# A change to a kernel

A Trainium2 kernel in raw Bass. Each change is traced through the code before it is run; then its result is given, and at the end why.

## The inputs

From the reference program:

~~~python
kernel_name = 'mk_recurrent_d2_jaxref_r8_923da4'
~~~

The reference program's inputs, by name, type and shape:

~~~text
L0_attn_x: float32 [16, 256, 128]
L0_attn_conv_w: float32 [128, 1, 4]
L0_attn_conv_b: float32 [128]
L0_attn_W_r: float32 [128, 128]
L0_attn_b_r: float32 [128]
L0_attn_W_i: float32 [128, 128]
L0_attn_b_i: float32 [128]
L0_attn_log_a: float32 [128]
L0_attn_W_out: float32 [128, 128]
L0_attn_gamma: float32 [128]
L0_ffn_ln1_g: float32 [128]
L0_ffn_ln1_b: float32 [128]
L0_ffn_w_qkv: float32 [128, 384]
L0_ffn_b_qkv: float32 [384]
L0_ffn_w_o: float32 [128, 128]
L0_ffn_b_o: float32 [128]
L0_ffn_ln2_g: float32 [128]
L0_ffn_ln2_b: float32 [128]
L0_ffn_gate_w: float32 [128, 8]
L0_ffn_gate_b: float32 [8]
L0_ffn_W1: float32 [8, 128, 512]
L0_ffn_b1: float32 [8, 512]
L0_ffn_W2: float32 [8, 512, 128]
L0_ffn_b2: float32 [8, 128]
L1_attn_qkv_w: float32 [384, 128]
L1_attn_q_norm_w: float32 [8]
L1_attn_q_norm_b: float32 [8]
L1_attn_k_norm_w: float32 [8]
L1_attn_k_norm_b: float32 [8]
L1_attn_proj_w: float32 [128, 128]
L1_attn_proj_b: float32 [128]
L1_ffn_w_gate: float32 [352, 128]
L1_ffn_w_up: float32 [352, 128]
L1_ffn_w_down: float32 [128, 352]
~~~

## The kernel

This version passes the check below. Parts that the changes do not touch are left out, as marked.

~~~python
from contextlib import ExitStack
import numpy as np
import concourse.bass as bass
from concourse import mybir
F32 = mybir.dt.float32
BF16 = mybir.dt.bfloat16
I32 = mybir.dt.int32
ALU = mybir.AluOpType
ACT = mybir.ActivationFunctionType
AX = mybir.AxisListType
P = 128
D = 128
H = 16
DK = D // H
L = 256
TILE = 128
NT = 4
GROUP = NT * TILE
SEQS = GROUP // L
E = 8
DFF = 512
FC = DFF // P
I2 = 352
BLK = 16
NB_X = D // BLK
NB_H = I2 // BLK
JT = 4
HG = H // JT
SLOTS = 6
MAX_ROW = 96
VW = DK + 1
EPS = 1e-5
RMS_EPS = 1e-6
SCALE = float(DK) ** -0.5
SLOT_OF = (0, 3, 5)
STORES = 6
K_CHUNKS = ((0, 128), (128, 128), (256, 96))
VECS = ["conv_w0", "conv_w1", "conv_w2", "conv_w3", "conv_b", "b_r", "b_i", "log_a", "ln1_g", "ln1_b",
        "b_q", "b_k", "ln2_g", "ln2_b", "qn_w", "qn_b", "kn_w", "kn_b"]
VEC = {n: i for i, n in enumerate(VECS)}
NVEC = len(VECS)
MATS = ["W_r", "W_i", "W_out", "wq", "wk", "wv", "wo", "q1", "k1", "v1", "proj"]
MAT = {n: i for i, n in enumerate(MATS)}
ROWS_BC = ["b_v", "b_o", "gamma", "proj_b"]
ROWI = {n: i for i, n in enumerate(ROWS_BC)}
class Steps:
    def __init__(self, eng, sem, start=0):
        self.eng, self.sem, self.base, self.n = eng, sem, start, 0
    def turn(self, base):
        self.base, self.n = base, 0
    def mark(self, ins):
        self.n += 1
        ins.then_inc(self.sem, 1)
    def sync(self):
        self.eng.wait_ge(self.sem, self.base + self.n)
    def link(self, ins):
        self.mark(ins)
        self.sync()
def tiles(g, n=NT):
    return bass.ds(g * NT, n)
def bc_last(t, n, w):
    return t[:, 0:n].unsqueeze(2).broadcast_to([P, n, w])
class Shared:
    def __init__(self, nc):
        self.nc = nc
        self.count = 0
    def name(self, name):
        self.count += 1
        return f"{name}_{self.count}"
    def sem(self, name):
        return self.nc.alloc_semaphore(self.name(name))
    def sb(self, ctx, name, shape, dt=F32):
        return ctx.enter_context(self.nc.sbuf_tensor(self.name(name), shape, dt))
    def ps(self, ctx, name, shape, dt=F32):
        return ctx.enter_context(self.nc.psum_tensor(self.name(name), shape, dt))
    def v(self, name):
        i = VEC[name]
        return self.vec[:, i:i + 1]
    def m(self, name):
        return self.mat[:, MAT[name], :]
    def rowbc(self, name, n):
        return self.row[:, ROWI[name], :].unsqueeze(1).broadcast_to([P, n, D])
def build(nc, x, vecs, b1v, mats, w1, w2, b2, gate_w, rows, gate_b, w4, consts, out):
    with ExitStack() as top:
        S = Shared(nc)
        T = x.shape[0]
        S.NG, S.NSEQ, S.NTILE, S.out = T // GROUP, T // L, T // TILE, out
        S.q_scr = [nc.dram_tensor(f"q_scratch{l}", [SLOTS, DK, H, T], BF16).ap() for l in range(2)]
        S.k_scr = [nc.dram_tensor(f"k_scratch{l}", [SLOTS, DK, H, T], BF16).ap() for l in range(2)]
# ... lines 90 to 132 left out
def by_block(t):
    return t.rearrange("p (b k) -> p b k", k=BLK)
def fp4_largest(dve, src, nblk, amax):
    return dve.tensor_reduce(amax[:, 0:nblk], by_block(src), AX.X, ALU.max, apply_absolute_value=True)
def fp4_prepare(dve, st, src, nblk, w, m, amax, rs, meanwhile={}):
    def after(step, ins=None):
        if ins is not None:
            st.mark(ins)
        if step in meanwhile:
            meanwhile[step]()
        st.sync()
# ... lines 144 to 152 left out
def fp4_round(eng, st, w, m, meanwhile=lambda: None):
    st.mark(eng.tensor_tensor(w, w, m, ALU.add))
    meanwhile()
    st.sync()
    return eng.tensor_tensor(w, w, m, ALU.subtract)
def fp4_value(eng, w, nblk, amax, q):
    return eng.tensor_tensor(by_block(q), by_block(w), bc_last(amax, nblk, BLK), ALU.mult)
def phase_setup(S, x, vecs, b1v, mats, w1, w2, b2, gate_w, rows, gate_b, w4, cst, consts):
    nc = S.nc
    NW = 6 * P + I2
    NWB = NW // BLK
    N_LOADS = 9
# ... lines 165 to 180 left out
        def _(sp):
            sp.dma_start(w4_sb[:], w4).then_inc(S.w4_in, 16)
            sp.dma_start(cst[:], consts[0:P, :].rearrange("p (i n) -> p i n", n=P)).then_inc(S.w_in, 16)
            sp.dma_start(S.x_all[:], x.rearrange("(t p) c -> p t c", p=P)).then_inc(S.x_in, 16)
            sp.wait_ge(S.w_in, 16 * N_LOADS)
            sp.wait_ge(S.x_in, 16)
            sp.dma_start(S.w1_sb[:], w1).then_inc(S.moe_in, 16)
            sp.dma_start(S.w2_sb[:], w2).then_inc(S.moe_in, 16)
        @block.scalar
        def _(act):
            def bcast(ap, n):
                return ap.rearrange("(o n) -> o n", o=1).broadcast_to([P, n])
# ... lines 193 to 218 left out
        def _(pool):
            pool.memset(S.m_half[:], -0.5).then_inc(pool_done, 1)
            pool.memset(S.eps_c[:], EPS).then_inc(pool_done, 1)
            pool.memset(S.quarter[:], 0.25).then_inc(pool_done, 1)
            pool.memset(S.one[:], 1.0).then_inc(pool_done, 1)
            pool.memset(S.v_all[:], 1.0).then_inc(pool_done, 1)
            for u in range(2):
                pool.memset(S.qs[u][:], 0.0).then_inc(pool_done, 1)
            pool.wait_ge(pool_done, 7)
            for u in range(2):
                pool.memset(S.ks[u][MAX_ROW:P], 1.0).then_inc(pool_done, 1)
        @block.vector
        def _(dve):
            st = Steps(dve, steps_dve)
            for u in range(2):
                dve.memset(S.ks[u][0:MAX_ROW], 0.0).then_inc(operands_set, 1)
            dve.wait_ge(S.w4_in, 16)
            st.mark(fp4_largest(dve, w4_sb[:], NWB, amax))
            st.link(fp4_prepare(dve, st, w4_sb[:], NWB, w4n[:], w4m[:], amax, rsc))
            st.link(fp4_round(dve, st, w4n[:], w4m[:]))
            fp4_value(dve, w4n[:], NWB, amax, w4q[:]).then_inc(w4_ready, 1)
            dve.wait_ge(exp_ready, 1)
            st.link(dve.tensor_scalar(lna[:, 1:2], lna[:, 0:1], 1.0, None, ALU.add))
            dve.reciprocal(lna[:, 2:3], lna[:, 1:2]).then_inc(base_ready, 1)
# ... lines 243 to 256 left out
def norm_stats(dve, st, src, stats, mv, ve, eps, stats_ready):
    for n in range(NT):
        last = dve.bn_stats(stats[:, n, :], src(n))
    st.link(last)
    dve.sem_inc(stats_ready, 1)
    for n in range(NT):
        last = dve.bn_aggr(mv[:, n, :], stats[:, n, :])
    st.link(last)
    return dve.tensor_scalar(ve[:, 0:NT], mv[:, :, 1], eps, None, ALU.add)
def pipeline(eng, ng, turn):
    turn(-1, 1, True, False, False)
    turn(0, 0, True, True, False)
    if ng > 2:
        with eng.Fori(0, (ng - 2) // 2) as pair:
            turn(pair * 2 + 1, 1, True, True, True)
            turn(pair * 2 + 2, 0, True, True, True)
    turn(ng - 1, 1, False, True, True)
    turn(ng, 0, False, False, True)
def store_all_parts(sp, S, layer, parts, ready, stored):
    def store(g, u):
        cols = bass.ds(g * GROUP, GROUP)
        for part in range(3):
            sp.wait_ge(ready[part], g + 1)
            n, at = 3 - part, SLOT_OF[part]
            sp.dma_start(S.k_scr[layer][at:at + n, :, :, cols].rearrange("s d h t -> (d h) s t"),
                         parts[u][:, 1, part, :].unsqueeze(1).broadcast_to([P, n, GROUP])).then_inc(stored[u], 16)
            n, at = part + 1, SLOT_OF[2 - part]
            sp.dma_start(S.q_scr[layer][at:at + n, :, :, cols].rearrange("s d h t -> (d h) s t"),
                         parts[u][:, 0, 0:n, :]).then_inc(stored[u], 16)
# ... lines 286 to 290 left out
def parts_free(eng, stored, g, u):
    eng.wait_ge(stored[u], (g - u) * (16 * STORES // 2) + 16)
def phase_pre0(S):
    nc = S.nc
    NG = S.NG
    with ExitStack() as ctx:
# ... lines 297 to 323 left out
        def _(sp):
            for u in range(2):
                sp.sem_inc(stored[u], 16)
            store_all_parts(sp, S, 0, parts, (part1_ready, part2_ready, parts_ready), stored)
# ... lines 328 to 355 left out
        def _(dve):
            sa, sn, sbh = Steps(dve, steps_ahead), Steps(dve, steps_now), Steps(dve, steps_behind)
            PER_AHEAD, PER_NOW = 2, 3
            def convolve_and_variances(now, ahead):
                x3 = xn_t[:].rearrange("p (s t) -> p s t", t=L)
                def tap(back):
                    return dve.scalar_tensor_tensor(xc[:, :, back:], x3[:, :, :L - back],
                                                    S.v(f"conv_w{3 - back}"), xc[:, :, back:], ALU.mult, ALU.add)
# ... lines 364 to 397 left out
                                              rstd_x[:, n:n + 1], ALU.subtract, ALU.mult)
                last.then_inc(xn_ready, 1)
                dve.wait_ge(xn_ready, g + 1)
                dve.wait_ge(rstd_h_ready, g + 1)
                dve.wait_ge(hn_turned, g + 1)
                for n in range(NT):
                    last = dve.tensor_scalar(hn[:, n, :], xn[:, n, :], rstd_h[:, n:n + 1], None, ALU.mult)
                last.then_inc(hn_ready, 1)
                assert sa.n == PER_AHEAD, sa.n
            def left_over(g, u):
                dve.wait_ge(part1_ready, g + 1)
                dve.wait_ge(parts_ready, g)
                for i, (ps, bias) in enumerate(((p_q, "b_q"), (p_k, "b_k"))):
                    last = dve.scalar_tensor_tensor(rest[:, i, :], ps[:], S.v(bias), parts[u][:, i, 0, :],
                                                     ALU.add, ALU.subtract)
                last.then_inc(rest_ready, 1)
            def keep_v(g):
                for n in range(NT):
                    last = dve.tensor_tensor(S.v_all[:, bass.ds(g * NT + n, 1), :, 0:DK],
                                              p_v[:, n * D:(n + 1) * D].rearrange("p (h d) -> p h d", d=DK),
                                              S.row[:, ROWI["b_v"], :].rearrange("p (h d) -> p h d", d=DK), ALU.add)
                last.then_inc(v_kept, 1)
            def gate(g):
                dve.wait_ge(a2_ready, g + 1)
                dve.tensor_scalar(a2[:], a2[:], 1.0, None, ALU.min).then_inc(clip_ready, 1)
                dve.scalar_tensor_tensor(gi[:], ti[:], 1.0, xc[:].rearrange("p s t -> p (s t)"), ALU.add, ALU.mult
                                         ).then_inc(gated, 1)
                assert sn.n == PER_NOW, sn.n
            def scale_input(g):
                sbh.turn(g)
                dve.wait_ge(gated, g + 2)
                dve.wait_ge(sc_ready, g + 1)
                sbh.mark(dve.tensor_tensor(gi[:], gi[:], sc[:], ALU.mult))
            def scan(g):
                sbh.sync()
                dve.wait_ge(s_done, g + 1)
                for s in range(SEQS):
                    cols = slice(s * L, (s + 1) * L)
                    last = dve.tensor_tensor_scan(hs[:, cols], a[:, cols], gi[:, cols], 0.0, ALU.mult, ALU.add)
                last.then_inc(hs_ready, 1)
            def mean_squares(g):
                dve.wait_ge(ss_ready, g + 1)
                dve.tensor_scalar(ms[:], ssq[:], 1.0 / D, RMS_EPS, ALU.mult, ALU.add).then_inc(ms_ready, 1)
            def keep_s(g):
                dve.wait_ge(rms_ready, g + 1)
                for n in range(NT):
                    last = dve.scalar_tensor_tensor(S.s_all[:, bass.ds(g * NT + n, 1), :],
                                                      p_s[:, n * D:(n + 1) * D], rms[:, n:n + 1],
                                                      S.row[:, ROWI["gamma"], :], ALU.mult, ALU.mult)
                last.then_inc(s_kept, 1)
            def turn(t, u, ahead, now, behind):
                convolve_and_variances(t if now else None, t + 1 if ahead else None)
                if behind:
                    scale_input(t - 1)
                if now:
                    left_over(t, u)
                if behind:
                    scan(t - 1)
                if now:
                    keep_v(t)
                if ahead:
                    norms(t + 1)
                if behind:
                    mean_squares(t - 1)
                if now:
                    gate(t)
                if behind:
                    keep_s(t - 1)
            for free in (s_kept, v_kept, conv_ready, gated, hs_ready, rest_ready):
                dve.sem_inc(free, 1)
            pipeline(dve, NG, turn)
        @block.scalar
        def _(act):
            st = Steps(act, steps_act)
            def first_part(g, u):
                st.turn(g)
                act.wait_ge(qkv_done, g + 1)
                parts_free(act, stored, g, u)
                act.activation(parts[u][:, 0, 0, :], p_q[:], ACT.Identity, bias=S.v("b_q"))
                act.activation(parts[u][:, 1, 0, :], p_k[:], ACT.Identity, bias=S.v("b_k")
                               ).then_inc(part1_ready, 1)
            def decay(g):
                act.wait_ge(gates_done, g + 1)
                act.wait_ge(gated, g + 1)
                act.activation(tr[:], p_r[:], ACT.Tanh, bias=S.hb_r[:], scale=0.5)
                act.activation(ti[:], p_i[:], ACT.Tanh, bias=S.hb_i[:], scale=0.5).then_inc(tanh_ready, 1)
                act.wait_ge(tanh_ready, g + 2)
                act.wait_ge(hs_ready, g + 1)
                st.link(act.activation(a[:], tr[:], ACT.Exp, bias=S.c4[:], scale=S.c4[:]))
                act.activation(a2[:], a[:], ACT.Square).then_inc(a2_ready, 1)
            def second_part(g, u):
                act.wait_ge(rest_ready, g + 2)
                act.copy(parts[u][:, :, 1, :], rest[:]).then_inc(part2_ready, 1)
            def squares_of(g):
                act.wait_ge(s_done, g + 2)
                for n in range(NT):
                    last = act.activation(squares[:, n, :], p_s[:, n * D:(n + 1) * D], ACT.Square,
                                           accum_out=ssq[:, n:n + 1])
                last.then_inc(ss_ready, 1)
            def turned(g):
                act.wait_ge(xn_turned, g + 2)
                act.wait_ge(conv_ready, g + 1)
                act.copy(xn_t[:], p_xn[:]).then_inc(xnt_ready, 1)
                act.wait_ge(hn_turned, g + 2)
                act.activation(h1_t[:], p_hn[:], ACT.Identity, bias=S.v("ln1_b"), scale=S.v("ln1_g")
                               ).then_inc(ht_ready, 1)
            def scale(g):
                act.wait_ge(clip_ready, g + 1)
                act.activation(sc[:], a2[:], ACT.Sqrt, bias=S.quarter[:], scale=-0.25).then_inc(sc_ready, 1)
            def turn(t, u, ahead, now, behind):
                if now:
                    first_part(t, u)
                    decay(t)
                if behind:
                    squares_of(t - 1)
                if ahead:
                    turned(t + 1)
                if now:
                    scale(t)
                    second_part(t, u)
            for free in (xnt_ready, ht_ready, tanh_ready):
                act.sem_inc(free, 1)
            pipeline(act, NG, turn)
        @block.tensor
        def _(pe):
            def gates(g):
                pe.wait_ge(conv_ready, g + 2)
                pe.wait_ge(tanh_ready, g + 1)
                xcf = xc[:].rearrange("p s t -> p (s t)")
                pe.matmul(p_r[:], S.m("W_r"), xcf, start=True, stop=True)
                pe.matmul(p_i[:], S.m("W_i"), xcf, start=True, stop=True).then_inc(gates_done, 1)
            def project_s(g):
                pe.wait_ge(hs_ready, g + 2)
                pe.wait_ge(s_kept, g + 1)
                for n in range(NT):
                    last = pe.matmul(p_s[:, n * D:(n + 1) * D], hs[:, n * P:(n + 1) * P], S.m("W_out"),
                                     start=True, stop=True)
                last.then_inc(s_done, 1)
            def qkv(g):
                pe.wait_ge(xn_ready, g + 1)
                pe.wait_ge(xnt_ready, g + 1)
                for n in range(NT):
                    last = pe.transpose(p_xn[:, n * P:(n + 1) * P], xn[:, n, :], S.ident)
                last.then_inc(xn_turned, 1)
                pe.wait_ge(hn_ready, g + 1)
                pe.wait_ge(ht_ready, g + 1)
                for n in range(NT):
                    last = pe.transpose(p_hn[:, n * P:(n + 1) * P], hn[:, n, :], S.ident)
                last.then_inc(hn_turned, 1)
                pe.wait_ge(ht_ready, g + 2)
                pe.wait_ge(rest_ready, g + 1)
                pe.wait_ge(v_kept, g + 1)
                pe.matmul(p_q[:], S.m("wq"), h1_t[:], start=True, stop=True)
                pe.matmul(p_k[:], S.m("wk"), h1_t[:], start=True, stop=True)
                for n in range(NT):
                    last = pe.matmul(p_v[:, n * D:(n + 1) * D], h1_t[:, n * P:(n + 1) * P], S.m("wv"),
                                     start=True, stop=True)
                last.then_inc(qkv_done, 1)
            def turn(t, u, ahead, now, behind):
                if now:
                    gates(t)
                if behind:
                    project_s(t - 1)
                if ahead:
                    qkv(t + 1)
            for free in (xn_turned, hn_turned, s_done):
                pe.sem_inc(free, 1)
            pipeline(pe, NG, turn)
def phase_attention(S, layer):
    nc = S.nc
    NB = S.NSEQ
    HALF = H // 2
    with ExitStack() as ctx:
        sb = lambda n, shape, dt=F32: S.sb(ctx, n, shape, dt)
        sem = S.sem
        ks, qs = S.ks, S.qs
        vs = [sb(f"vs{u}", [P, 2, H, VW]) for u in range(2)]
        N_BANK, N_PR = 4, 4
        pr = [sb(f"pr{i}", [P, JT, L]) for i in range(N_PR)]
        neg_max = sb("neg_max", [P, 2, 2, HALF])
        max_rest = sb("max_rest", [P, 2, HALF])
        max_parts = [sb(f"max_parts{i}", [P, 2, 3, HALF], BF16) for i in range(2)]
        max_rows = [sb(f"max_rows{i}", [3 * HALF, L], BF16) for i in range(2)]
        o_raw = sb("o_raw", [P, HG, L])
        o_rec, o_n, o_t = sb("o_rec", [P, 2, H]), sb("o_n", [P, 2, H, DK]), sb("o_t", [P, L])
        bank = [S.ps(ctx, f"bank{i}", [P, 512]) for i in range(N_BANK)]
        score = [S.ps(ctx, f"score{i}", [P, 2, L]) for i in range(2)]
        p_o = S.ps(ctx, "p_o", [P, HG, L])
        operands_in = [[sem(f"operands_in{u}{half}") for half in range(2)] for u in range(2)]
        rows_in = [sem("rows_in0"), sem("rows_in1")]
        o_set, v_copied = sem("o_set"), sem("v_copied")
        bank_full, bank_free, pr_free = sem("bank_full"), sem("bank_free"), sem("pr_free")
        score_full, exp_done = sem("score_full"), sem("exp_done")
        steps_split, steps_norm = sem("steps_split"), sem("steps_norm")
        parts_ready = sem("max_parts")
        turn_started = sem("turn_started")
        o_moved, o_turned = sem("o_moved"), sem("o_turned")
        STEPS = 2 * HG
        block = ctx.enter_context(nc.Block())
        HALVES = 2 * STEPS
        MOVE0, MOVE1 = 5, 0
        LAG = 1
        AT = {1: ([], [("norm", 0)]), 2: ([("rows", 1)], [("norm", 1)]), 3: ([], [("norm", 2)]),
              4: ([], [("norm", 3)]), 5: ([], [("rows", 0)])}
        LATE = 1
        CARRIED = H - 2 * LATE
        def of_next(what):
            return what[0] == "max" and what[1] < CARRIED or what == ("rows", 0)
        def sequence_of(what, b):
            return b + 1 if of_next(what) else b - 1 if what[0] == "norm" else b
        def plan(s, maxima, norm):
            head = (2 * (s - LATE)) % H
            rows, rest = AT.get(s, ([], []))
            uses = [("max", head)] + rows + [("max", head + 1)] + rest
            return [x for x in uses if (maxima or not of_next(x)) and (norm or x[0] != "norm")]
        FIRST = [x for s in range(LATE, STEPS) for x in plan(s, True, False) if of_next(x)]
        SEQ0 = [x for s in range(STEPS) for x in plan(s, True, False)]
        SEQ = [x for s in range(STEPS) for x in plan(s, True, True)]
        assert 2 * len(SEQ) % N_BANK == 0
        BASE0 = len(FIRST)
        BASE1 = BASE0 + len(SEQ0)
        def base(b, kind):
            return 0 if kind == "first" else BASE0 if kind == "start" else BASE1 + (b - 1) * len(SEQ)
        def bank_of(kind, u, i):
            before = {"first": 0, "start": BASE0, "middle": BASE1 + (1 - u) * len(SEQ), "last": BASE1}[kind]
            return bank[(before + i) % N_BANK]
        def sequences(eng, seq):
            seq(0, 0, "start")
            if NB > 2:
                with eng.Fori(0, (NB - 2) // 2) as pair:
                    seq(pair * 2 + 1, 1, "middle")
                    seq(pair * 2 + 2, 0, "middle")
            seq(NB - 1, 1, "last")
        def steps(kind):
            i = 0
            for s in range(STEPS):
                uses = plan(s, kind != "last", kind != "start")
                yield s, i, uses
                i += len(uses)
        LAST = [x for s in range(STEPS) for x in plan(s, False, True)]
        USES = {"first": FIRST, "start": SEQ0, "middle": SEQ, "last": LAST}
        def left(b, kind, what):
            return base(b, kind) + USES[kind].index(what) + 1 + N_BANK
        @block.sync
        def _(sp):
            def load(b, u, half):
                cols, heads = bass.ds(b * L, L), slice(half * HALF, (half + 1) * HALF)
                for scr, dst in ((S.k_scr[layer], ks[u]), (S.q_scr[layer], qs[u])):
                    sp.dma_start(dst[0:SLOTS * DK, heads, :],
                                 scr[:, :, heads, cols].rearrange("s d h t -> (s d) h t")
                                 ).then_inc(operands_in[u][half], 16)
            def maxima_to_queries(c, u, half, ready):
                sp.wait_ge(bank_free, ready)
                sp.dma_start(qs[u][MAX_ROW:MAX_ROW + 3, half * HALF:(half + 1) * HALF, :], max_rows[half][:]
                             ).then_inc(rows_in[half], 16)
            for u in range(2):
                for half in range(2):
                    load(u, u, half)
            def follow(b, u, kind):
                sp.wait_ge(score_full, b * HALVES + HALVES // 2)
                load(b + 2, u, 0)
                maxima_to_queries(b + 1, 1 - u, 0, left(b, kind, ("rows", 0)))
                sp.wait_ge(score_full, (b + 1) * HALVES)
                load(b + 2, u, 1)
                maxima_to_queries(b + 1, 1 - u, 1, left(b + 1, "middle", ("rows", 1)))
            maxima_to_queries(0, 0, 0, left(0, "first", ("rows", 0)))
            maxima_to_queries(0, 0, 1, left(0, "start", ("rows", 1)))
            follow(0, 0, "start")
            if NB > 4:
                with sp.Fori(0, (NB - 4) // 2) as pair:
                    follow(pair * 2 + 1, 1, "middle")
                    follow(pair * 2 + 2, 0, "middle")
            follow(NB - 3, 1, "middle")
            maxima_to_queries(NB - 1, 1, 0, left(NB - 2, "middle", ("rows", 0)))
            maxima_to_queries(NB - 1, 1, 1, left(NB - 1, "last", ("rows", 1)))
            for half in range(2):
                sp.wait_ge(rows_in[half], 16 * NB)
        @block.gpsimd
        def _(pool):
            def copy_v(b, u):
                pool.tensor_copy(vs[u][:], S.v_all[:, bass.ds(2 * b, 2), :, :]).then_inc(v_copied, 1)
            st = Steps(pool, steps_split)
            def split(c, half, ready):
                parts, maxima = max_parts[half], neg_max[:, half]
                st.turn((c * 2 + half) * 2)
                pool.wait_ge(bank_free, ready)
                ones = S.one[:].unsqueeze(2).broadcast_to([P, 2, HALF])
                st.link(pool.tensor_tensor(parts[:, :, 0, :], maxima, ones, ALU.mult))
                pool.tensor_tensor(max_rest[:], maxima, parts[:, :, 0, :], ALU.subtract)
                st.link(pool.tensor_tensor(parts[:, :, 1, :], maxima, parts[:, :, 0, :], ALU.subtract))
                pool.tensor_tensor(parts[:, :, 2, :], max_rest[:], parts[:, :, 1, :], ALU.subtract
                                   ).then_inc(parts_ready, 1)
            copy_v(0, 0)
            copy_v(1, 1)
            split(0, 0, left(0, "first", ("max", HALF - 1)))
            split(0, 1, left(0, "start", ("max", H - 1)))
            split(1, 0, left(0, "start", ("max", HALF - 1)))
            if NB > 2:
                with pool.Fori(0, (NB - 2) // 2) as pair:
                    for u in range(2):
                        b = pair * 2 + u + 1
                        split(b, 1, left(b, "middle", ("max", H - 1)))
                        pool.wait_ge(pr_free, b * STEPS + N_PR)
                        copy_v(b + 1, u)
                        split(b + 1, 0, left(b, "middle", ("max", HALF - 1)))
            split(NB - 1, 1, left(NB - 1, "last", ("max", H - 1)))
        @block.vector
        def _(dve):
            sn = Steps(dve, steps_norm)
            def consume(c, use, bk, what):
                kind, i = what
                if kind == "max":
                    dve.wait_ge(bank_full, use + 1)
                    dve.tensor_reduce(neg_max[:, i // HALF, :, i % HALF:i % HALF + 1],
                                      bk[:].rearrange("p (q t) -> p q t", t=L), AX.X, ALU.max, negate=True
                                      ).then_inc(bank_free, 1)
                elif kind == "rows":
                    dve.wait_ge(bank_full, use + 1)
                    if not (isinstance(c, int) and c == 0):
                        dve.wait_ge(rows_in[i], 16 * c)
                    dve.tensor_copy(max_rows[i][:], bk[0:3 * HALF, 0:L // 2].bitcast(BF16)).then_inc(bank_free, 1)
                else:
                    norm(c, use, bk, i)
            def norm(c, use, bk, stage):
                dve.wait_ge(bank_full, use + 1)
                if stage < 2:
                    sn.turn((c * 2 + stage) * 1)
                    heads = bk[:].rearrange("p (h r) -> p h r", r=32)
                    sn.link(dve.reciprocal(o_rec[:, stage, :].unsqueeze(2), heads[:, :, DK:VW]))
                    dve.tensor_tensor(o_n[:, stage], heads[:, :, 0:DK],
                                      o_rec[:, stage, :].unsqueeze(2).broadcast_to([P, H, DK]), ALU.mult
                                      ).then_inc(bank_free, 1)
                elif stage == 2:
                    dve.tensor_copy(o_t[:], bk[:, 0:L]).then_inc(bank_free, 1)
                else:
                    proj = bk[:, 0:2 * D].rearrange("p (n c) -> p n c", c=D)
                    two = bass.ds(2 * c, 2)
                    if layer == 0:
                        dve.tensor_tensor(S.y_all[:, two, :], S.y_all[:, two, :], proj, ALU.add
                                          ).then_inc(bank_free, 1)
                    else:
                        dve.tensor_tensor(S.s_all[:, two, :], proj, S.rowbc("proj_b", 2), ALU.add
                                          ).then_inc(bank_free, 1)
            def seq(b, u, kind):
                for s, first, uses in steps(kind):
                    for i, what in enumerate(uses, first):
                        consume(sequence_of(what, b), base(b, kind) + i, bank_of(kind, u, i), what)
            dve.memset(p_o[:], 0.0).then_inc(o_set, 1)
            dve.sem_inc(bank_free, N_BANK)
            for i, what in enumerate(FIRST):
                consume(0, i, bank_of("first", 0, i), what)
            sequences(dve, seq)
            for stage in range(4):
                i = len(LAST) + stage
                consume(NB - 1, base(NB - 1, "last") + i, bank_of("last", 1, i), ("norm", stage))
        @block.scalar
        def _(act):
            def move_output(b, half):
                act.wait_ge(pr_free, b * STEPS + (half + 1) * (STEPS // 2) + N_PR)
                act.wait_ge(o_turned, b + 1)
                two = slice(2 * half, 2 * half + 2)
                act.copy(o_raw[:, two, :], p_o[:, two, :]).then_inc(o_moved, 1)
            def seq(b, u, kind):
                for s in range(STEPS):
                    act.wait_ge(pr_free, b * STEPS + s + 1)
                    for k in range(2):
                        act.wait_ge(score_full, b * HALVES + 2 * s + k + 1)
                        act.activation(pr[s % N_PR][:, 2 * k:2 * k + 2, :], score[k][:], ACT.Exp, scale=SCALE
                                       ).then_inc(exp_done, 1)
                    if s == MOVE1 and kind != "start":
                        move_output(b - 1, 1)
                    if s == MOVE0:
                        move_output(b, 0)
            act.sem_inc(exp_done, 2)
            act.sem_inc(o_moved, 2)
            sequences(act, seq)
            move_output(NB - 1, 1)
        @block.tensor
        def _(pe):
            def produce(c, u, use, bk, what, stage_before=None):
                kind, i = what
                pe.wait_ge(bank_free, use + 1)
                if kind == "max":
                    if i % HALF == 0:
                        pe.wait_ge(operands_in[u][i // HALF], (c - u) * 16 + 32)
                    for qt in range(2):
                        last = pe.matmul(bk[:, qt * L:(qt + 1) * L], qs[u][0:MAX_ROW, i, qt * P:(qt + 1) * P],
                                         ks[u][0:MAX_ROW, i, :], start=True, stop=True)
                elif kind == "rows":
                    pe.wait_ge(parts_ready, c * 2 + i + 1)
                    pe.sem_inc(turn_started, 1)
                    turned = bk[0:3 * HALF, 0:L // 2].bitcast(BF16)
                    for qt in range(2):
                        last = pe.transpose(turned[:, qt * P:(qt + 1) * P],
                                            max_parts[i][:, qt, :, :].rearrange("p k h -> p (k h)"), S.ident_b[:])
                elif i < 2:
                    if i == 0:
                        pe.wait_ge(o_moved, 2 * c + 4)
                    for hg in range(HG):
                        last = pe.transpose(bk[:, hg * P:(hg + 1) * P], o_raw[:, hg, i * P:(i + 1) * P], S.ident)
                elif i == 2:
                    pe.sem_inc(o_turned, 1)
# ... lines 800 to 822 left out
            def values(b, u, s):
                hg, kt = divmod(s, 2)
                if s == 0:
                    pe.wait_ge(v_copied, b + 1)
                if s % (STEPS // 2) == 0:
                    pe.wait_ge(o_moved, 2 * b + 1 + s // (STEPS // 2))
                pe.wait_ge(exp_done, b * HALVES + 2 * s + 4)
                for j in range(JT):
                    last = pe.matmul(p_o[32 * j:32 * j + VW, hg, :], vs[u][:, kt, hg * JT + j, :],
                                     pr[s % N_PR][:, j, :], start=kt == 0, stop=kt == 1)
                last.then_inc(pr_free, 1)
            def seq(b, u, kind):
                for s, first, uses in steps(kind):
                    scores(b, u, s)
                    for i, what in enumerate(uses, first):
                        parity = u if sequence_of(what, 0) == 0 else 1 - u
                        before = left(b, kind, ("norm", what[1] - 1)) if what in (("norm", 2), ("norm", 3)) else None
                        produce(sequence_of(what, b), parity, base(b, kind) + i, bank_of(kind, u, i), what, before)
                    if s >= LAG:
                        values(b, u, s - LAG)
                    elif kind != "start":
                        values(b - 1, 1 - u, STEPS + s - LAG)
            pe.sem_inc(pr_free, N_PR)
            pe.sem_inc(o_turned, 1)
# ... lines 847 to 849 left out
            sequences(pe, seq)
            for s in range(STEPS - LAG, STEPS):
                values(NB - 1, 1, s)
            for stage in range(4):
# ... lines 854 to 856 left out
def phase_moe(S):
    nc = S.nc
    NG = S.NG
    with ExitStack() as ctx:
# ... lines 861 to 873 left out
        N_H, N_HID = 4, 2 * FC
# ... lines 875 to 891 left out
        CHUNKS = E * FC
        block = ctx.enter_context(nc.Block())
        def groups(eng, group):
            group(0, 0, True, first=True)
            group(1, 1, True)
            if NG > 4:
                with eng.Fori(0, (NG - 4) // 2) as pair:
                    i = pair * 2
                    group(i + 2, 0, True)
                    group(i + 3, 1, True)
            group(NG - 2, 0, True)
            group(NG - 1, 1, False)
        @block.gpsimd
        def _(pool):
            def root(ready, g, var, out, done):
                pool.wait_ge(ready, g + 1)
                pool.tensor_tensor(out[:], var[:], S.m_half[:, 0:NT], ALU.pow).then_inc(done, 1)
            root(var_ready, 0, ve, rstd, rstd_ready)
            with pool.Fori(0, NG - 1) as g:
                root(var_ready, g + 1, ve, rstd, rstd_ready)
                root(next_var_ready, g, next_ve, next_rstd, next_rstd_ready)
            root(next_var_ready, NG - 1, next_ve, next_rstd, next_rstd_ready)
        @block.vector
        def _(dve):
            st, sg, sx = Steps(dve, steps_dve), Steps(dve, steps_gate), Steps(dve, steps_next)
            def next_norm(g):
                sx.turn(g * 2)
                dve.wait_ge(next_normed, g + 1)
                dve.sem_inc(S.stats_ready, 1)
                norm_stats(dve, sx, lambda n: S.x_all[:, bass.ds(g * NT + n, 1), :], next_stats, next_mv, next_ve,
                           EPS, S.stats_ready).then_inc(next_var_ready, 1)
                dve.wait_ge(next_rstd_ready, g + 1)
                for n in range(NT):
                    last = dve.tensor_scalar(S.y_all[:, bass.ds(g * NT + n, 1), :],
                                             S.x_all[:, bass.ds(g * NT + n, 1), :], next_mv[:, n, 0:1],
                                             next_rstd[:, n:n + 1], ALU.subtract, ALU.mult)
                last.then_inc(next_normed, 1)
            PER_NORM, PER_ROUTE = 2, 10
            def norm(g, u):
                st.turn(g * (PER_NORM + PER_ROUTE))
                norm_stats(dve, st, lambda n: S.y_all[:, bass.ds(g * NT + n, 1), :], stats, mv, ve, EPS, S.stats_ready
                           ).then_inc(var_ready, 1)
                dve.wait_ge(rstd_ready, g + 1)
                dve.wait_ge(hn_turned, g)
                for n in range(NT):
                    last = dve.tensor_scalar(hn[:, n, :], S.y_all[:, bass.ds(g * NT + n, 1), :], mv[:, n, 0:1],
                                              rstd[:, n:n + 1], ALU.subtract, ALU.mult)
                last.then_inc(hn_ready, 1)
                assert st.n == PER_NORM, st.n
# ... lines 941 to 963 left out
            def start_acc(g, u):
                dve.wait_ge(b2_done, g + 1)
                dve.tensor_tensor(acc[u][:], S.y_all[:, tiles(g), :], p_t[:].rearrange("p (n c) -> p n c", c=D),
                                  ALU.add).then_inc(acc_set, 1)
# ... lines 968 to 1002 left out
            def norm(g, u):
                act.wait_ge(hn_turned, g + 1)
                act.activation(h2_t[u][:], p_t[:], ACT.Identity, bias=S.v("ln2_b"), scale=S.v("ln2_g")
                               ).then_inc(ht_ready, 1)
            def route(g, u):
                act.wait_ge(shifted, g + 1)
                act.activation(ex[:], ex[:], ACT.Exp).then_inc(exp_ready, 1)
            def turn_weights(g, u):
                act.wait_ge(ew_turned, g + 1)
                act.wait_ge(b2_done, g)
                act.copy(ewt[:], p_m[0:E, :]).then_inc(ewt_ready, 1)
# ... lines 1014 to 1037 left out
            def norm(g, u):
                pe.wait_ge(hn_ready, g + 1)
                pe.wait_ge(acc_set, g)
                for n in range(NT):
                    last = pe.transpose(p_t[:, n * P:(n + 1) * P], hn[:, n, :], S.ident)
                last.then_inc(hn_turned, 1)
            def logits(g, u):
                pe.wait_ge(ht_ready, g + 1)
                pe.wait_ge(ewt_ready, g)
                for n in range(NT):
                    last = pe.matmul(p_m[:, n * E:(n + 1) * E], h2_t[u][:, n * P:(n + 1) * P], S.gw_sb[:],
                                     start=True, stop=True)
                last.then_inc(logits_done, 1)
            def turn_weights(g, u):
                pe.wait_ge(ew_ready, g + 1)
                for n in range(NT):
                    last = pe.transpose(p_m[0:E, n * P:(n + 1) * P], ew[u][:, n, :], S.ident)
                last.then_inc(ew_turned, 1)
            def bias2(g, u):
                pe.wait_ge(ewt_ready, g + 1)
                for n in range(NT):
                    last = pe.matmul(p_t[:, n * D:(n + 1) * D], ewt[:, n * P:(n + 1) * P], S.b2_sb[:],
                                     start=True, stop=True)
                last.then_inc(b2_done, 1)
            def second(g, e):
                pe.wait_ge(hid_full, (g * E + e + 1) * FC + N_H)
                pe.wait_ge(y_free, (g * E + e + 1) * NT)
                for n in range(NT):
                    for f in range(FC):
                        last = pe.matmul(p_y[e % 2][:, n, :], hid[(e * FC + f) % N_HID][:, n * P:(n + 1) * P],
                                         S.w2_sb[:, e, f, :], start=f == 0, stop=f == FC - 1)
                last.then_inc(y_full, 1)
# ... lines 1070 to 1092 left out
def phase_pre1(S):
    nc = S.nc
    NG = S.NG
    with ExitStack() as ctx:
# ... lines 1097 to 1118 left out
        K_THEN_Q = (1, 0)
        block = ctx.enter_context(nc.Block())
        @block.sync
        def _(sp):
            for u in range(2):
                sp.sem_inc(stored[u], 16)
            store_all_parts(sp, S, 1, parts, (part1_ready, part2_ready, parts_ready), stored)
        @block.gpsimd
        def _(pool):
            with pool.Fori(0, NG) as g:
                pool.wait_ge(xn_turned, g + 1)
                pool.tensor_copy(xn[:], S.y_all[:, tiles(g), :]).then_inc(xn_ready, 1)
        @block.vector
        def _(dve):
            sn, sbh = Steps(dve, steps_now), Steps(dve, steps_behind)
            PER_NOW, PER_BEHIND = 1, 2
            def head_variances(g):
                sn.turn(g * PER_NOW)
                dve.wait_ge(sq_ready, g + 1)
                dve.tensor_reduce(head_var[:].rearrange("p n i h -> p (n i) h"),
                                  sq[:].rearrange("p n i (d h) -> p (n i) h d", h=H), AX.X, ALU.add
                                  ).then_inc(head_var_ready, 1)
            def head_norms(g):
                dve.wait_ge(head_std_ready, g + 1)
                sn.link(dve.reciprocal(head_std[:], head_std[:]))
                for i in K_THEN_Q:
                    by_head = lambda t: t.rearrange("p n (d h) -> p n d h", h=H)
                    dve.tensor_tensor(
                        by_head(nrm[:, :, i, :]), by_head(raw[:, :, i * D:(i + 1) * D]),
                        head_std[:, :, i, :].unsqueeze(2).broadcast_to([P, NT, DK, H]), ALU.mult
                        ).then_inc(nrm_ready, 1)
                assert sn.n == PER_NOW, sn.n
            def centre_k(g):
                sbh.turn(g * PER_BEHIND)
                dve.wait_ge(nrm_t_ready, 2 * g + 3)
                sbh.link(dve.tensor_reduce(k_sum[:], nrm_t[:, 1, :].rearrange("p (s t) -> p s t", t=L),
                                           AX.X, ALU.add))
                sbh.link(dve.tensor_scalar(k_mean[:], k_sum[:], 1.0 / L, None, ALU.mult))
                for s in range(SEQS):
                    k = nrm_t[:, 1, s * L:(s + 1) * L]
                    last = dve.tensor_scalar(k, k, k_mean[:, s:s + 1], None, ALU.subtract)
                last.then_inc(centred, 1)
            def left_over(g, u):
                dve.wait_ge(part1_ready, g + 1)
                dve.tensor_tensor(rest[:], nrm_t[:], parts[u][:, :, 0, :], ALU.subtract).then_inc(rest_ready, 1)
            def third_part(g, u):
                dve.wait_ge(part2_ready, g + 1)
                dve.tensor_tensor(parts[u][:, :, 2, :], rest[:], parts[u][:, :, 1, :], ALU.subtract
                                  ).then_inc(parts_ready, 1)
                assert sbh.n == PER_BEHIND, sbh.n
            def turn(t, u, ahead, now, behind):
                if behind:
                    centre_k(t - 1)
                if now:
                    head_variances(t)
                if behind:
                    left_over(t - 1, 1 - u)
                if now:
                    head_norms(t)
                if behind:
                    third_part(t - 1, 1 - u)
# ... lines 1180 to 1240 left out
def phase_ffn1(S):
    nc = S.nc
    NG = S.NG
    with ExitStack() as ctx:
        sb = lambda n, shape, dt=F32: S.sb(ctx, n, shape, dt)
        sem = S.sem
        NX, NH = GROUP // BLK, NT * NB_H
# ... lines 1248 to 1265 left out
        def turns(eng, turn):
            turn(0, True, False)
            if NG > 2:
                with eng.Fori(0, (NG - 2) // 2) as pair:
                    turn(pair * 2 + 1, False, False)
                    turn(pair * 2 + 2, False, False)
            turn(NG - 1, False, True)
        @block.sync
        def _(sp):
            sp.sem_inc(stored, 16)
            with sp.Fori(0, NG) as g:
                sp.wait_ge(out_ready, g + 1)
                sp.dma_start(out_v[:, tiles(g), :], o[:]).then_inc(stored, 16)
            sp.wait_ge(stored, 16 * NG + 16)
        z3 = z[:].rearrange("p (n c) -> p n c", c=D)
        def pair_cols(t, i):
            return t[:, 2 * i * I2:2 * (i + 1) * I2].rearrange("p (n c) -> p n c", c=I2)
# ... lines 1283 to 1285 left out
            def values(w, nblk, amax, q, done):
                fp4_value(pool, w[:], nblk, amax, q[:]).then_inc(done, 1)
            def round_input(g):
                st.turn(g * 2)
                pool.wait_ge(x_scaled, g + 1)
                st.link(fp4_round(pool, st, xw[:], xm[:]))
                values(xw, NX, amax_x, xq, xq_ready)
            def output(g):
                pool.wait_ge(z_scaled, g + 1)
                pool.wait_ge(stored, g * 16 + 16)
                pool.tensor_tensor(o[:], z3, S.x_all[:, tiles(g), :], ALU.add).then_inc(out_ready, 1)
            def turn(g, first, last):
                if not last:
                    round_input(g + 1)
                if not first:
                    output(g - 1)
                pool.wait_ge(h_rounded, g + 1)
                values(hn, NH, amax_h, hq, hq_ready)
# ... lines 1304 to 1309 left out
            def gate(g, i):
                dve.wait_ge(th_ready, g * 2 + i + 1)
                dve.scalar_tensor_tensor(pair_cols(hg, i), pair_cols(th, i), 1.0, p_gate[:, :, 0:I2],
                                         ALU.add, ALU.mult).then_inc(gate_free, 1)
            def up(g, i):
                dve.wait_ge(gate_free, g * 2 + i + 2)
                dve.wait_ge(up_full, g * 2 + i + 1)
                dve.scalar_tensor_tensor(pair_cols(hv, i), pair_cols(hg, i), 0.5, p_up[:, :, 0:I2],
                                         ALU.mult, ALU.mult).then_inc(up_free, 1)
            def output_gate(g):
                dve.wait_ge(tz_ready, g + 1)
                dve.scalar_tensor_tensor(z[:], tz[:], 1.0, p_z[:], ALU.add, ALU.mult).then_inc(z_kept, 1)
            def output_scale(g):
                dve.wait_ge(z_kept, g + 2)
                dve.scalar_tensor_tensor(z3, z3, 0.5, S.s_all[:, tiles(g), :], ALU.mult, ALU.mult
                                         ).then_inc(z_scaled, 1)
            def source(g):
                return S.y_all[:, tiles(g), :].rearrange("p n c -> p (n c)")
            def largest_input(g):
                sx.turn(g * FP4_STEPS)
                sx.mark(fp4_largest(dve, source(g), NX, amax_x))
            def round_input(g, meanwhile={}):
                fp4_prepare(dve, sx, source(g), NX, xw[:], xm[:], amax_x, rsc, meanwhile).then_inc(x_scaled, 1)
# ... lines 1333 to 1363 left out
            def inputs(g):
                act.wait_ge(xq_turned, g + 1)
                act.copy(xq_t[:], p_t[0][:]).then_inc(xt_ready, 1)
            def tanh(g, i):
                act.wait_ge(gate_full, g * 2 + i + 1)
                act.activation(pair_cols(th, i), p_gate[:, :, 0:I2], ACT.Tanh, scale=0.5).then_inc(th_ready, 1)
            def hidden(g):
                act.wait_ge(hq_turned, g + 1)
                for i, (_, n) in enumerate(K_CHUNKS):
                    act.copy(hq_t[0:n, i, :], p_t[i][0:n, :]).then_inc(ht_ready, 1)
            def output(g):
                act.wait_ge(z_done, g + 1)
                act.activation(tz[:], p_z[:], ACT.Tanh, scale=0.5).then_inc(tz_ready, 1)
            def turn(g, first, last):
                tanh(g, 1)
                if not first:
                    hidden(g - 1)
                    output(g - 1)
                if not last:
                    inputs(g + 1)
                    tanh(g + 1, 0)
# ... lines 1385 to 1391 left out
            def inputs(g):
                pe.wait_ge(xq_ready, g + 1)
                for n in range(NT):
                    last = pe.transpose(p_t[0][:, n * P:(n + 1) * P], xq[:, n * P:(n + 1) * P], S.ident)
                last.then_inc(xq_turned, 1)
                pe.wait_ge(xt_ready, g + 1)
            def gate_up(g, pair):
                for i, (free, dst, full) in enumerate(((gate_free, p_gate, gate_full), (up_free, p_up, up_full))):
                    pe.wait_ge(free, g * 2 + pair + 1)
                    for j in range(2):
                        n = 2 * pair + j
                        last = pe.matmul(dst[:, j, 0:I2], xq_t[:, n * P:(n + 1) * P], S.wgu_t[:, i, :],
                                         start=True, stop=True)
                    last.then_inc(full, 1)
# ... lines 1406 to 1419 left out
            def turn(g, first, last):
                gate_up(g, 1)
                if not first:
                    down(g - 1)
                if not last:
                    inputs(g + 1)
                    gate_up(g + 1, 0)
# ... lines 1427 to 1430 left out
_OUT = "out_dram"
# ... lines 1432 to 1447 left out
    def by_rows(w):
        t = np.zeros((3 * P, D), np.float32)
        t[0:I2] = w
        return t.reshape(3, P, D).transpose(1, 0, 2).reshape(P, 3 * D)
# ... lines 1452 to 1465 left out
def kernel(**inputs):
    import concourse.bacc as bacc
    from concourse.bass_utils import run_bass_kernel_spmd
    arrays = layout(inputs)
    nc = bacc.Bacc("TRN2", target_bir_lowering=False, num_devices=1)
    aps = [nc.dram_tensor(n, t.shape, mybir.dt.from_np(t.dtype), kind="ExternalInput").ap()
           for n, t in arrays.items()]
    out = nc.dram_tensor(_OUT, arrays["x_dram"].shape, F32, kind="ExternalOutput").ap()
    build(nc, *aps, out)
    r = run_bass_kernel_spmd(nc, [arrays], core_ids=[0])
    return r.results[0][_OUT].reshape(np.asarray(inputs["L0_attn_x"]).shape)
~~~

## The check

Each version is built for the chip and then run in the instruction-level simulator with its race detector on. The run must end, and the outputs must be finite and agree with the reference within bounds. A version can fail by a data race, a semaphore race, a deadlock, NaN or inf, wrong values, a read of memory that it has not written, or a refusal by the build. The simulator fills memory that was never written with NaN and refuses most reads of bytes that still belong to an earlier tile.

## Change 1, to the kernel above

~~~diff
--- before.py
+++ after.py
@@ -595,8 +595,8 @@
         STEPS = 2 * HG
         block = ctx.enter_context(nc.Block())
         HALVES = 2 * STEPS
-        MOVE0, MOVE1 = 5, 0
-        LAG = 1
+        MOVE0, MOVE1 = 6, 1
+        LAG = 2
         AT = {1: ([], [("norm", 0)]), 2: ([("rows", 1)], [("norm", 1)]), 3: ([], [("norm", 2)]),
               4: ([], [("norm", 3)]), 5: ([], [("rows", 0)])}
         LATE = 1
~~~

### Trace

1. The single hunk is in `phase_attention` and changes two lines. `MOVE0, MOVE1` goes from 5, 0 to 6, 1: the ScalarE steps at which `move_output` copies the halves of `p_o` to `o_raw`. `LAG` goes from 1 to 2: how many steps the TensorE `values` call trails `scores`. Touched: `pr` slots, `p_o`, `o_raw`, and the semaphores `pr_free`, `exp_done`, `o_moved`, `o_turned`. `AT`, which places the `norm` uses, and `LATE` are unchanged.

2. Constants: HG = 4, STEPS = 8, HALVES = 16, N_PR = 4. In the TensorE `seq`, each step runs `scores`, then every `produce`, then one `values`. With LAG 2, sequence 0 ("start") runs no `values` at s = 0 and 1, then `values(0,0)` at s = 2 up to `values(0,5)` at s = 7. Sequence 1 runs `values(0,6)` at s = 0, `values(0,7)` at s = 1 and `values(1,0)` at s = 2. The tail `range(STEPS - LAG, STEPS)` covers 6 and 7, so each `values` call is made exactly once.

3. Does the `pr` ring of four still turn? ScalarE at step s waits `pr_free >= b * 8 + s + 1`, and `pr_free` starts at 4. At b = 0, s = 4 it needs 5, which is `values(0,0)`, issued at TensorE step 2. At b = 0, s = 7 it needs 8, which is `values(0,3)`, issued at step 5. At b = 1, s = 1 it needs 10, which is `values(0,5)`, issued at step 7 of sequence 0. The slack shrinks by one step, but these waits are met.

4. Is the first half moved safely? `move_output(0, 0)` at s = 6 waits `pr_free >= 0 + 4 + 4 = 8`, reached by `values(0,3)` at TensorE step 5. It reads heads groups 0 and 1, which are 2 × 256 fp32 = 2 KiB, one PSUM bank of `p_o`. `values(0,4)` to `(0,7)` write the other bank. `values(0,4)` waits `o_moved >= 2`, satisfied by `act.sem_inc(o_moved, 2)`. The `o_turned >= 1` wait is met by `pe.sem_inc(o_turned, 1)`. After this move `o_moved` is 3. No conflict arises here.

5. Is the second half moved before it is needed? In sequence 1, `AT[1]` is `([], [("norm", 0)])`, and `plan(1, ...)` keeps it because kind is not "start". `sequence_of` gives c = b - 1 = 0. In `produce`, the branch `if i == 0: pe.wait_ge(o_moved, 2 * c + 4)` requires `o_moved >= 4`. The fourth count comes only from `move_output(0, 1)`.

6. `move_output(0, 1)` now runs on ScalarE at b = 1, s = MOVE1 = 1, after that step's two exponentials. It waits `pr_free >= 0 * 8 + 2 * 4 + 4 = 12`. `pr_free` is 4 plus one per finished `values`, so 12 needs all eight, `values(0,7)` included.

7. Where is `values(0,7)` in the TensorE stream? From step 2, it is at b = 1, s = 1, after the loop over `uses`. The `norm` 0 `produce` is inside that loop, hence ahead of it. So TensorE waits for `o_moved` 4 in front of the matmuls that would bring `pr_free` from 11 to 12. ScalarE waits for 12 before it increments `o_moved` from 3 to 4. Each waits on the other.

8. Could something break the ring? `pr_free` is incremented in `values` and by the initial `pe.sem_inc(pr_free, N_PR)`, both on TensorE; the printed `o_moved` increments are all on ScalarE. The wait is an instruction of the TensorE stream ahead of the `values` matmuls. The Trainium skill's TensorE page limits that engine's reordering to pulling weight loads ahead, with matmuls kept in program order, so `values(0,7)` does not overtake. With LAG 1, `values(0,7)` was at s = 0 of sequence 1, before `norm` 0 at s = 1, which closed the chain; the new LAG puts it behind.

9. Does execution reach that point? `values(0,6)` at b = 1, s = 0 waits `exp_done >= 0 + 12 + 4 = 16`: 2 initial plus 14 exponentials, all in sequence 0. The two `max` uses at s = 1 precede `norm` 0, and their bank waits depend on VectorE consumption that LAG does not alter. The wait lines of `scores` are left out, but even a stall there would come before the same unmeetable pair.

10. Remaining places: `copy_v(b + 1, u)` waits `pr_free >= b * 8 + 4`, which is `values(b-1,7)`, so `vs` reuse stays ordered. The queue's loads follow `score_full`, which LAG does not move. Neither yields an earlier fault.

11. Weighing: the cycle of steps 5 to 7 occurs on every schedule, at step 1 of the second sequence of the first attention layer, whether that sequence is "middle" or "last". No race was found ahead of it. The forecast is a deadlock between TensorE and ScalarE.

Verdict before the run: it deadlocks (chance of passing: 2 in 100).

### Result

The version deadlocked.

~~~text
DeadlockException: Deadlock detected!
simulate(): machine quiescent with 14 timeline(s) still parked — deadlock:
  Core 0: PE waits for ACT, ACT waits for PE.
  The program has branches, so an instruction said to be still to come may never run.
  Core 0: PE is stuck at I-2322 (Matmult, kernel.py:797): o_moved_165 (Sem122) is 3 and must be >= 4. ACT I-1822 (TensorCopy, kernel.py:759) would add 1, but comes 1 instruction after I-1821, where ACT is stuck; 6 more instructions would add to it.
  Core 0: ACT is stuck at I-1821 (EventSemaphore, just before kernel.py:759): pr_free_158 (Sem115) is 11 and must be >= 12. PE I-2290 (Matmult, kernel.py:831) adds 1 on each pass of its loop, and PE is stuck in that loop at I-2322; 25 more instructions would add to it.
  Core 0: DVE is stuck at I-1494 (Reciprocal, kernel.py:726): bank_full_156 (Sem113) is 37 and must be >= 38. PE I-2276 (Matmult, kernel.py:784) adds 1 on each pass of its loop, and PE is stuck in that loop at I-2322; 5
~~~

## Trying a fix

Trace step 7: PE at line 797 holds `o_moved` 3 of 4, ACT before line 759 holds `pr_free` 11 of 12. `AT` still puts `("norm", 0)` at step 1, ahead of `values(0,7)`. The normalisation stages must move one step later, like `LAG` and both moves.

~~~diff
--- before.py
+++ after.py
@@ -598,6 +598,6 @@
         MOVE0, MOVE1 = 6, 1
         LAG = 2
-        AT = {1: ([], [("norm", 0)]), 2: ([("rows", 1)], [("norm", 1)]), 3: ([], [("norm", 2)]),
-              4: ([], [("norm", 3)]), 5: ([], [("rows", 0)])}
+        AT = {2: ([("rows", 1)], [("norm", 0)]), 3: ([], [("norm", 1)]), 4: ([], [("norm", 2)]),
+              5: ([], [("norm", 3), ("rows", 0)])}
         LATE = 1
         CARRIED = H - 2 * LATE
~~~

`norm` 0 at step 2 follows `values(b - 1, 7)` at the end of step 1, so `pr_free` can reach 12 and ACT can raise `o_moved` to 4. `norm` 2 at step 4 still raises `o_turned` before the move at step 6. `SEQ` keeps 22 uses, so the bank ring closes, and both `rows` uses keep their steps. The left-out waits in `scores` and the later `norm` stages are the remaining risk, a small one. Chance of passing: 90 in 100.

The patched version passed the check.

The run confirms the cure on the second attention sequence and the later ones, in the simulator; the patched version was not run on a chip. `LAG = 2` and both moves stay. The patch gives up `norm` 0 at step 1, and step 5 now holds `norm` 3 and `rows` 0. "must move one step later" is too strong: only `norm` 0 had to move behind `values(b - 1, 7)`; the later stages must still keep their order behind it, with `norm` 2 early enough for the `o_turned` wait of the first-half move.

## Why change 1 failed

The rule comes from the code: `norm` 0 of a sequence reads `o_raw`, so it needs that sequence's second move, which needs all eight of its `values` calls. The last of these must therefore stand ahead of `norm` 0 in the TensorE stream. Only the step numbers in `AT` and the old `LAG` kept that order.

A chip would hang too, since the waits are in program order on both engines.

The trace in hindsight. The forecast was right. Step 7 decided it, with step 6 supplying the arithmetic. The passing patched version bears them out: it keeps the new lag and both moves, and changes only the steps of the `norm` uses.

Step 9 touched the left-out waits of `scores` and did not rest on them. The result settles that doubt: TensorE did reach `norm` 0. It also bears out step 4's count, since `o_moved` had counted the first half's move.

To carry over. When a software-pipeline lag is changed, find in each engine's stream where the delayed call now falls relative to the waits there, including those placed by a separate table such as `AT`. A wait that needs that call, even through another engine, must not stand ahead of it in the same stream.
